# A change to a kernel

A Trainium2 kernel in raw Bass. Each change is traced through the code before it is run; then its result is given, and at the end why.

## The inputs

From the reference program:

~~~python
kernel_name = 'mk_seq_preln_d1_jaxref_r8_515cb0'
~~~

The reference program's inputs, by name, type and shape:

~~~text
L0_attn_x: float32 [8, 512, 256]
L0_attn_Wq: float32 [256, 256]
L0_attn_bq: float32 [256]
L0_attn_Wk: float32 [64, 256]
L0_attn_bk: float32 [64]
L0_attn_Wv: float32 [64, 256]
L0_attn_bv: float32 [64]
L0_attn_Wo: float32 [256, 256]
L0_attn_bo: float32 [256]
L0_ffn_gate_w: float32 [64, 256]
L0_ffn_gu_w: float32 [64, 128, 256]
L0_ffn_dp_w: float32 [64, 256, 64]
L0_ffn_sh_gate_w: float32 [64, 256]
L0_ffn_sh_up_w: float32 [64, 256]
L0_ffn_sh_down_w: float32 [256, 64]
L0_ffn_sh_gate1_w: float32 [1, 256]
~~~

## The kernel

This version passes the check below. Parts that the changes do not touch are left out, as marked.

~~~python
from contextlib import ExitStack
import numpy as np
import concourse.bass as bass
from concourse import mybir
F32 = mybir.dt.float32
F32R = mybir.dt.float32r
BF16 = mybir.dt.bfloat16
I32 = mybir.dt.int32
U32 = mybir.dt.uint32
ALU = mybir.AluOpType
ACT = mybir.ActivationFunctionType
AX = mybir.AxisListType
P = 128
BATCH, SEQ, D = 8, 512, 256
HEADS, KV_HEADS, HEAD_D = 16, 4, 16
KV_D = KV_HEADS * HEAD_D
QK_D = D + KV_D
QKV_D = D + 2 * KV_D
PAIRS_OF_HEADS = HEADS // 2
TILES = SEQ // P
TOKENS = BATCH * SEQ
ALL_TILES = TOKENS // P
KC = D // P
EXPERTS, INNER, TOP = 64, 64, 8
GU = 2 * INNER
SHARED = 2 * INNER + 1
ROUTED = TOKENS * TOP
BLOCKS = ROUTED // P + EXPERTS
ROW = D + 3 * TOP
C_IDX, C_RW, C_DST = D, D + TOP, D + 2 * TOP
EPS = 1e-5
MASKED = -1e30
SKIP = 65536.0
C_IDENT, C_MASK1, C_MASK2, C_TRI, C_PIDX = 0, P, 2 * P, 3 * P, 4 * P
C_COS = 5 * P
C_SIN = C_COS + TILES * 8
C_NSIN = C_SIN + TILES * 8
C_BQKV = C_NSIN + TILES * 8
C_BO = C_BQKV + QKV_D
C_BLK = C_BO + D
C_DSTC = C_BLK + BLOCKS
C_END = C_DSTC + ALL_TILES * TOP
def held(value):
    return max(value, 0) if isinstance(value, int) else value
def build(nc, x, const, wqkv, wo, wroute, wgu, wdp, wshd, out):
    rows_d = nc.dram_tensor("rows_d", (BLOCKS * P, ROW), F32, kind="Internal").ap()
    res_d = nc.dram_tensor("res_d", (ROUTED, D), F32, kind="Internal").ap()
    x2_d = nc.dram_tensor("x2_d", (TOKENS, D + SHARED), F32, kind="Internal").ap()
    x_v = x.rearrange("b (t p) h -> (b t) p h", p=P)
    x2_v = x2_d.rearrange("(t p) h -> t p h", p=P)
    with ExitStack() as top:
        sem = lambda n: top.enter_context(nc.semaphore(n))
        ksb = lambda n, s, d: top.enter_context(nc.sbuf_tensor(n, s, d))
        cst = ksb("cst", [P, C_END], F32)
        shd_w = ksb("shd_w", [INNER, D], F32)
        taken = ksb("taken", [EXPERTS, BLOCKS], F32)
        ident = cst[:, C_IDENT:C_IDENT + P]
        met_pe, met_dve, met_pool = sem("waits_met_pe"), sem("waits_met_dve"), sem("waits_met_pool")
        with ExitStack() as ctx:
            sb = lambda n, s, d: ctx.enter_context(nc.sbuf_tensor(n, s, d))
            ps = lambda n, s: ctx.enter_context(nc.psum_tensor(n, s, F32))
            two = lambda n, s, d: [sb(f"{n}{k}", s, d) for k in range(2)]
            wqkv_s = sb("wqkv_s", [P, KC, QKV_D], F32)
            wo_s = sb("wo_s", [P, KC, D], F32)
            wroute_s = sb("wroute_s", [P, KC, EXPERTS + SHARED], F32)
            ident_r = sb("ident_r", [P, P], F32R)
            ident_b = sb("ident_b", [P, P], BF16)
# ... lines 68 to 141 left out
            BLANKS = 8
            PIECE = BLOCKS // BLANKS
            def blanks_for(b):
                blocks = (b + 1) * SEQ * TOP // P + EXPERTS - 1
                return min(BLANKS, -(-blocks // PIECE))
            UNIT = 5
            SLOTS = PAIRS_OF_HEADS * UNIT
            PRE_AT, PRE_EVERY, PRE_PARTS = 2, 9, 11
            POST_AT, POST_EVERY, POST_PARTS = 11, 7, 8
            SCATTER_AT = 12
            def beat(steps, h, par, pre=True, main=True, behind=True, late=True):
                nxt = (h, 1) if par == 0 else (h + 1, 0)
                prv = (h, 0) if par == 1 else (h - 1, 1)
                for slot in range(SLOTS):
# ... lines 156 to 172 left out
                    steps["products"](*ago, s)
            def program(eng, steps):
                for name in ("main", "pre", "post", "route", "scatter", "products"):
                    steps.setdefault(name, lambda *a: None)
# ... lines 177 to 192 left out
            def _(sp):
                sp.dma_start(cst[:], const).then_inc(s_const, 16)
                sp.dma_start(wqkv_s[:], wqkv).then_inc(s_const, 16)
                sp.dma_start(wo_s[:], wo).then_inc(s_const, 16)
                sp.dma_start(wroute_s[:], wroute).then_inc(s_const, 16)
                sp.dma_start(shd_w[:], wshd).then_inc(s_const, 16)
                def pre(h, par, t, k):
                    tile = (h * 2 + par) * TILES + t
                    if k == -PRE_AT:
                        sp.wait_ge(s_xn, held(tile - TILES + 1))
                        sp.dma_start(xin[:, t, :], x_v[bass.ds(tile, 1)].rearrange("a p h -> p (a h)")
                                     ).then_inc(s_x[t], 16)
                def post(h, par, t, k):
                    tile = (h * 2 + par) * TILES + t
                    if k == 0:
                        sp.wait_ge(s_xb, held(tile - 1))
                        sp.dma_start(xr[t % 2][:], x_v[bass.ds(tile, 1)].rearrange("a p h -> p (a h)")
                                     ).then_inc(s_xr[t % 2], 16)
                    if k == 7:
                        sp.wait_ge(s_x2, tile + 1)
                        sp.wait_ge(s_pre, tile + 1)
                        sp.dma_start(x2_v[bass.ds(tile, 1)].rearrange("a p h -> p (a h)"), x2[t % 2][:]
                                     ).then_inc(s_x2out[t % 2], 16)
                program(sp, {"pre": pre, "post": post})
                sp.wait_ge(s_x2out[0], 16 * ALL_TILES // 2)
                sp.wait_ge(s_x2out[1], 16 * ALL_TILES // 2)
            @block.gpsimd
            def _(pool):
# ... lines 221 to 241 left out
                def pre(h, par, t, k):
                    tile, u = (h * 2 + par) * TILES + t, t % 2
                    if k == 0:
                        pool.wait_ge(s_ln1, tile + 1)
                        pool.sem_inc(met_pool)
                        pool.tensor_scalar(rstd[u][:], mv[u][:, 1:2], EPS, None, ALU.add).then_inc(s_var1, 1)
                        pool.wait_ge(s_var1, tile + 1)
                        pool.tensor_tensor(rstd[u][:], rstd[u][:], minus_half[:], ALU.pow).then_inc(s_rstd1, 1)
                    if k == 4:
# ... lines 251 to 255 left out
                        pool.tensor_tensor(rot[u][:, :, 1, :], heads[:, :, 0, :], sin(C_SIN),
                                           ALU.mult).then_inc(s_rot, 1)
                def post(h, par, t, k):
                    tile, u = (h * 2 + par) * TILES + t, t % 2
                    if k == 1:
                        pool.wait_ge(s_xr[u], 16 * ((h * 2 + par) * 2 + t // 2 + 1))
                        pool.wait_ge(s_x2, held(tile - 1))
                        pool.tensor_tensor(xb[u][:], xr[u][:], cst[:, C_BO:C_BO + D], ALU.add).then_inc(s_xb, 1)
                    if k == 3:
                        pool.wait_ge(s_ln2, tile + 1)
                        pool.sem_inc(met_pool)
                        pool.tensor_scalar(rstd2[u][:], mv2[u][:, 1:2], EPS, None, ALU.add).then_inc(s_var2, 1)
                        pool.wait_ge(s_var2, tile + 1)
                        pool.tensor_tensor(rstd2[u][:], rstd2[u][:], minus_half[:], ALU.pow).then_inc(s_rstd2, 1)
                def route(h, par, k):
                    b = h * 2 + par
                    c = lambda k, n=1: col[:, k:k + n]
                    def chained(ins, step):
                        ins.then_inc(s_pool, 1)
                        pool.wait_ge(s_pool, b * STEPS + step)
                        pool.sem_inc(met_pool)
                    STEPS = 12
# ... lines 278 to 294 left out
                    if k == 4:
                        pool.wait_ge(s_erec, b + 1)
                        pool.tensor_tensor(pay[par][:, :, C_RW:C_RW + TOP], etop[:],
                                           erec[:].to_broadcast([P, TILES, TOP]), ALU.mult).then_inc(s_rw, 1)
                    if k == 5:
                        pool.wait_ge(s_base, b + 1)
                        chained(pool.tensor_tensor(c(10), c(8), c(1), ALU.subtract), 6)
                        chained(pool.tensor_tensor(c(14), c(10), c(2), ALU.subtract), 7)
                        pool.tensor_tensor(diag[:], cst[0:EXPERTS, C_IDENT:C_IDENT + EXPERTS].unsqueeze(1)
                                           .to_broadcast([EXPERTS, 3, EXPERTS]),
                                           c(12, 3).unsqueeze(2).to_broadcast([EXPERTS, 3, EXPERTS]),
                                           ALU.mult).then_inc(s_diag, 1)
                        chained(pool.tensor_tensor(c(9), c(8), c(7), ALU.add), 8)
                        chained(pool.tensor_scalar(c(11), c(7), 0.0, c(14), ALU.is_gt, ALU.mult), 9)
# ... lines 309 to 311 left out
                    if k == 11:
                        pool.wait_ge(s_slot, b + 1)
                        pool.sem_inc(met_pool)
                        pool.tensor_scalar(slot_i[par][:], slot_f[:], -1.0, None, ALU.add).then_inc(s_sloti, 1)
                def scatter(h, par, n):
                    b = h * 2 + par
                    if n == 0:
                        pool.wait_ge(s_sloti, b + 1)
                        pool.wait_ge(s_rw, b + 1)
                        pool.sem_inc(met_pool)
                        for piece in range(blanks_for(b) if isinstance(b, int) else BLANKS):
                            pool.wait_ge(s_blank[piece], 16)
                    t, k = divmod(n, TOP)
                    pool.indirect_dma_start(
                        rows_d, bass.IndirectOffsetOnAxis(ap=slot_i[par][:, t, k:k + 1], axis=0),
                        pay[par][:, t, :], None).then_inc(s_scat[par], 16)
                program(pool, {"pre": pre, "post": post, "route": route, "scatter": scatter})
                for par in range(2):
                    pool.wait_ge(s_scat[par], 16 * TILES * TOP * BATCH // 2)
            @block.tensor
            def _(pe):
# ... lines 333 to 335 left out
                def pre(h, par, t, k):
# ... lines 337 to 350 left out
                    if k in (7, 8):
# ... lines 352 to 356 left out
                        for half in range(2):
# ... lines 358 to 362 left out
                            last.then_inc(s_split_ps, 1)
                def scores(h, par, p, bank, at, i, ab):
                    keys = (i + 1) * P
                    pe.matmul(ps1[:, bank, at:at + keys], qT[par][0:96, p, i * P:(i + 1) * P],
                              kT[par][0:96, 2 * (p // 2) + ab, 0:keys], start=True, stop=False)
                    return pe.matmul(ps1[:, bank, at + i * P:at + keys], ident_b[:], mask1[:],
                                     start=False, stop=True)
                def pass1(h, par, p, s):
                    U = (h * 2 + par) * PAIRS_OF_HEADS + p
# ... lines 372 to 391 left out
                def max_up(h, par, p, beside):
                    U = (h * 2 + par) * PAIRS_OF_HEADS + p
                    pe.wait_ge(s_msplit, U + 1)
                    if beside:
                        pe.wait_ge(s_red, 5 * U + 6)
                    for i in range(TILES):
                        last = pe.transpose(ps1[:, 0, i * P:(i + 1) * P].bitcast(F32R), mt[p % 2][:, i, :], ident_r[:])
                    last.then_inc(s_m_ps, 1)
                def scoresT(h, par, p, bank, at, kt, ab):
                    n = SEQ - kt * P
                    pe.matmul(ps2[:, bank, at:at + n], kT[par][:, 2 * (p // 2) + ab, kt * P:(kt + 1) * P],
                              qT[par][:, p, kt * P:SEQ], start=True, stop=False)
                    return pe.matmul(ps2[:, bank, at:at + P], ident_b[:], mask2[:], start=False, stop=True)
                def pass2(h, par, p, s):
                    U = (h * 2 + par) * PAIRS_OF_HEADS + p
# ... lines 407 to 418 left out
                def main(now, one, two, s):
                    if now:
                        pass1(*now, s)
                    if one and s == 1:
                        max_up(*one, now is not None)
                def products(one, two, s):
                    if s < 2 and two:
                        pass2(*two, s + 3)
                    if s >= 2 and one:
                        pass2(*one, s - 2)
                    if s >= 2 and two and two[2] % 2 == 1:
                        for kt in ((0,), (1,), (2, 3))[s - 2]:
                            pv(*two[0:2], two[2] // 2, kt)
# ... lines 432 to 509 left out
            def _(act):
# ... lines 511 to 513 left out
                def pre(h, par, t, k):
                    b = h * 2 + par
                    tile, u = b * TILES + t, t % 2
                    if k == 2:
                        act.wait_ge(s_xnT_ps, tile + 1)
                        act.wait_ge(s_qkv_ps, held(tile - 1))
                        act.copy(xnT[u][:], psp[:, 0, 0:D].rearrange("p (k n) -> p k n", k=KC)).then_inc(s_xnT, 1)
                    if k == 5:
                        act.wait_ge(s_rope, tile + 1)
# ... lines 523 to 546 left out
                def exps(h, par, p, s):
                    b = h * 2 + par
                    U = b * PAIRS_OF_HEADS + p
                    if s == 0 and p % 2 == 0:
                        act.wait_ge(s_pv, held(b * KV_HEADS + p // 2 - 1))
                    act.wait_ge(s_s2, 5 * U + s + 1)
                    act.activation(pexp[p % 4][:, s, :], ps2[:, (5 * p + s) % 2, :], ACT.Exp,
                                   scale=HEAD_D ** -0.5).then_inc(s_exp, 1)
                def main(now, one, two, s):
                    if now and isinstance(now[0], int):
                        n, off = divmod(3 * ((now[0] * 2 + now[1]) * SLOTS + now[2] * UNIT + s), SLOTS)
                        if n < BLANKS and off < 3:
                            act.dma_start(blanks[n], blank[:].unsqueeze(1).to_broadcast([P, PIECE, ROW])
                                          ).then_inc(s_blank[n], 16)
                    if s == 1 and one:
                        h, par, p = one
                        act.wait_ge(s_m_ps, (h * 2 + par) * PAIRS_OF_HEADS + p + 1)
                        act.copy(qT[par][96:128, p, :], ps1[96:128, 0, :].bitcast(F32R)).then_inc(s_m, 1)
                    if s == 0 and two and two[2] in (2, 4, 6):
                        take_o(*two[0:2], two[2] // 2 - 1)
                def products(one, two, s):
                    if s < 2 and two:
                        exps(*two, s + 3)
                    if s >= 2 and one:
                        exps(*one, s - 2)
                def take_o(h, par, g):
                    b = h * 2 + par
                    act.wait_ge(s_pv, b * KV_HEADS + g + 1)
                    act.wait_ge(s_o_ps, held(TILES * (b - 1)))
                    act.copy(oT[par][:, g, :], psv[:]).then_inc(s_oT, 1)
                def post(h, par, t, k):
                    tile, u = (h * 2 + par) * TILES + t, t % 2
                    if t == 0 and k == -1:
                        take_o(h, par, KV_HEADS - 1)
                    if k == 2:
                        act.wait_ge(s_yT_ps, tile + 1)
                        act.copy(yT[u][:], psq[:, 0:D].rearrange("p (k n) -> p k n", k=KC)).then_inc(s_yT, 1)
                    if k == 5:
                        act.wait_ge(s_x2T_ps, tile + 1)
                        act.copy(x2T[u][:], psq[:, 0:D].rearrange("p (k n) -> p k n", k=KC)).then_inc(s_x2T, 1)
                    if k == 6:
                        act.wait_ge(s_pre_ps, tile + 1)
                        act.copy(logit[par][:, t, :], psq[:, 0:EXPERTS])
                        act.wait_ge(s_x2out[u], held(16 * ((h * 2 + par) * 2 + t // 2)))
                        act.copy(x2[u][:, D:D + SHARED], psq[:, EXPERTS:EXPERTS + SHARED]).then_inc(s_pre, 1)
                def route(h, par, k):
                    b = h * 2 + par
                    if k == 1:
                        act.wait_ge(s_shift, b + 1)
                        act.activation(etop[:], etop[:], ACT.Exp).then_inc(s_etop, 1)
                    if k == 8:
                        act.wait_ge(s_rank_ps, b + 1)
                        act.copy(thd[:], psq[:, 384:512].rearrange("p (a e) -> p a e", a=2)).then_inc(s_thd, 1)
                program(act, {"pre": pre, "main": main, "products": products, "post": post, "route": route})
            @block.vector
            def _(dve):
# ... lines 603 to 606 left out
                dve.tensor_copy(mask2[:], cst[:, C_MASK2:C_MASK2 + P])
                dve.tensor_copy(tri_b[:], cst[:, C_TRI:C_TRI + P]).then_inc(s_conv, 1)
                dve.wait_ge(s_memset, 2)
                def pre(h, par, t, k):
# ... lines 611 to 617 left out
                    if k == 1:
# ... lines 619 to 621 left out
                        dve.tensor_scalar(xn[u][:], xin[:, t, :], mv[u][:, 0:1], rstd[u][:], ALU.subtract,
                                          ALU.mult).then_inc(s_xn, 1)
                    if k == 3:
                        dve.wait_ge(s_qkv_ps, tile + 1)
                        dve.wait_ge(s_rot, held(tile - 1))
                        dve.wait_ge(s_v, held(tile - 1))
                        dve.tensor_tensor(qkv[u][:], psp[:, 1, 0:QKV_D], cst[:, C_BQKV:C_BQKV + QKV_D],
                                          ALU.add).then_inc(s_qkv, 1)
                    if k == 4:
                        dve.wait_ge(s_qkv, tile + 1)
                        dve.wait_ge(s_hi, held(tile - 1))
                        dve.tensor_tensor(rope[u][:], qkv[u][:, 0:QK_D].rearrange("p (n a d) -> p n a d", a=2, d=8),
                                          cst[:, C_COS + 8 * t:C_COS + 8 * t + 8].unsqueeze(1).unsqueeze(1)
                                          .to_broadcast([P, QK_D // 16, 2, 8]), ALU.mult).then_inc(s_cosd, 1)
                    if k == 5:
                        dve.wait_ge(s_cosd, tile + 1)
                        dve.wait_ge(s_rot, tile + 1)
                        dve.tensor_tensor(rope[u][:], rope[u][:], rot[u][:], ALU.add).then_inc(s_rope, 1)
                    if k == 6:
                        dve.wait_ge(s_hi, tile + 1)
# ... lines 642 to 649 left out
                def main(now, one, two, s):
# ... lines 651 to 653 left out
                    U, u = (h * 2 + par) * PAIRS_OF_HEADS + p, p % 2
                    def largest(tile, bank, at, n, heads):
                        src = ps1[:, bank, at:at + n]
                        if len(heads) == 2:
                            src = src.rearrange("p (a n) -> p a n", a=2)
                        return dve.tensor_reduce(nmax[u][:, tile, heads[0]:heads[-1] + 1], src, AX.X, ALU.max,
                                                 negate=True)
# ... lines 661 to 674 left out
                def post(h, par, t, k):
                    b = h * 2 + par
                    tile, u = b * TILES + t, t % 2
                    if k == 0:
# ... lines 679 to 683 left out
                        dve.tensor_tensor(yb[u][:].rearrange("p (n d) -> p n d", d=HEAD_D), heads[:, :, 0:HEAD_D],
                                          rden[u][:].unsqueeze(2).to_broadcast([P, HEADS, HEAD_D]),
                                          ALU.mult).then_inc(s_y, 1)
                    if k == 3:
                        dve.wait_ge(s_att_ps, tile + 1)
                        dve.wait_ge(s_xb, tile + 1)
                        dve.wait_ge(s_x2out[u], held(16 * (b * 2 + t // 2)))
                        dve.tensor_tensor(x2[u][:, 0:D], psq[:, 0:D], xb[u][:], ALU.add).then_inc(s_x2, 1)
                        dve.wait_ge(s_x2, tile + 1)
                        dve.bn_stats(stat2[u][:], x2[u][:, 0:D]).then_inc(s_stat2, 1)
# ... lines 694 to 696 left out
                    if k == 4:
# ... lines 698 to 701 left out
                        dve.tensor_scalar(pay[par][:, t, 0:D], x2[u][:, 0:D], mv2[u][:, 0:1], rstd2[u][:],
                                          ALU.subtract, ALU.mult).then_inc(s_x2n, 1)
                    if k == 7:
                        dve.wait_ge(s_pre, tile + 1)
# ... lines 706 to 715 left out
                def route(h, par, k):
                    b = h * 2 + par
                    if k == 1:
                        dve.wait_ge(s_cnt_ps, b + 1)
                        dve.tensor_tensor(col[:, 4:5], psq[0:EXPERTS, 0:1], col[:, 0:1], ALU.add).then_inc(s_cnt, 1)
                    if k == 2:
                        dve.wait_ge(s_etop, b + 1)
                        dve.tensor_reduce(esum[:].rearrange("p t a -> p (t a)"), etop[:], AX.X,
                                          ALU.add).then_inc(s_esum, 1)
                        dve.wait_ge(s_esum, b + 1)
                        dve.reciprocal(erec[:], esum[:]).then_inc(s_erec, 1)
                    if k == 4:
                        dve.wait_ge(s_base_ps, b + 1)
                        dve.tensor_tensor(col[:, 8:9], psq[0:EXPERTS, 0:1], col[:, 3:4], ALU.add).then_inc(s_tk, 1)
                        dve.wait_ge(s_tk, 4 * b + 1)
                        dve.tensor_tensor(col[:, 3:4], psq[0:EXPERTS, 1:2], col[:, 3:4], ALU.add).then_inc(s_base, 1)
                    if k == 8:
                        dve.wait_ge(s_pool, 12 * b + 8)
# ... lines 734 to 739 left out
                    if k == 9:
                        dve.wait_ge(s_thd, b + 1)
                        rank = psq[:, 0:TILES * EXPERTS].rearrange("p (t e) -> p t e", e=EXPERTS)
                        wide = lambda a: thd[:, a, :].unsqueeze(1).to_broadcast([P, TILES, EXPERTS])
                        dve.tensor_tensor(place[:], rank, wide(0), ALU.is_ge).then_inc(s_pl, 1)
                        dve.wait_ge(s_pl, 4 * b + 1)
                        dve.tensor_tensor(place[:], place[:], wide(1), ALU.mult).then_inc(s_pl, 1)
                        dve.wait_ge(s_pl, 4 * b + 2)
                        dve.tensor_tensor(place[:], rank, place[:], ALU.add).then_inc(s_pl, 1)
                        dve.wait_ge(s_pl, 4 * b + 3)
                        dve.tensor_tensor(place[:], place[:], chosen[:], ALU.mult).then_inc(s_pl, 1)
                    if k == 10:
                        dve.wait_ge(s_pl, 4 * b + 4)
                        dve.sem_inc(met_dve)
                        for t in range(TILES):
                            last = dve.max(slot_f[:, t, :], place[:, t, :])
                        last.then_inc(s_slot, 1)
                program(dve, {"pre": pre, "main": main, "post": post, "route": route})
        with ExitStack() as ctx:
            sb = lambda n, s, d: ctx.enter_context(nc.sbuf_tensor(n, s, d))
            ps = lambda n, s: ctx.enter_context(nc.psum_tensor(n, s, F32))
            wgu_s = sb("wgu_s", [P, EXPERTS * KC * GU], F32)
            wdp_s = sb("wdp_s", [P, EXPERTS * D], F32)
            owner = sb("owner", [P, BLOCKS], F32)
            woff = sb("woff", [1, BLOCKS], I32)
            pidx_neg = sb("pidx_neg", [EXPERTS, P], F32)
            R = 4
            xg = sb("xg", [P, 2 * R, ROW], F32)
            xT = sb("xT", [P, 2, KC, P], F32)
            sg = sb("sg", [P, 2, INNER], F32)
            inner = sb("inner", [P, 2, P], F32)
            innerT = sb("innerT", [P, 2, P], F32)
            y = sb("y", [P, R, D], F32)
            hit = sb("hit", [P, 2, R, TOP], F32)
            hits = sb("hits", [P, 2, R, 2, TOP], F32)
            picked = sb("picked", [P, 2, R, 2], F32)
            dst_i = sb("dst_i", [P, 2 * R], I32)
            psA = ps("psA", [P, 2, SEQ])
            psB = ps("psB", [P, 2, SEQ])
            psC = ps("psC", [P, 2, SEQ])
            psD = ps("psD", [P, 2, SEQ])
            (e_w, e_neg, e_own_ps, e_own, e_woff, e_a_ps, e_a, e_b_ps, e_sg, e_in, e_c_ps, e_c, e_d_ps, e_d,
             e_hit, e_hits, e_pick, e_dst, e_zero) = [sem(n) for n in (
                 "weights_in pidx_negated owner_psum owner_ready woff_ready xgT_psum xgT_ready gu_psum silu_ready "
                 "inner_ready innerT_psum innerT_ready down_psum yrow_ready hit_ready hits_ready picked_ready "
                 "dst_ready zeros").split()]
            e_x = [sem(f"xg_in{k}") for k in range(2 * R)]
            e_out = [sem(f"y_out{k}") for k in range(R)]
            ROUNDS = BLOCKS // (2 * R)
            block = ctx.enter_context(nc.Block())
            def rounds(eng, *stages):
                def blocks(n, ks):
                    for k in ks:
                        for behind, stage in stages:
                            back = k < behind
                            if isinstance(n, int) and not 0 <= n * (2 * R) + k - behind < BLOCKS:
                                continue
                            stage(n - 1 if back else n, (k - behind) % (2 * R))
                blocks(0, range(2 * R))
                with eng.Fori(1, ROUNDS) as n:
                    blocks(n, range(2 * R))
                blocks(ROUNDS, range(max(behind for behind, _ in stages)))
            @block.sync
            def _(sp):
                half = EXPERTS * KC * GU // 2
                sp.dma_start(wgu_s[:, 0:half], wgu[:, 0:half]).then_inc(e_w, 16)
                sp.dma_start(wgu_s[:, half:], wgu[:, half:]).then_inc(e_w, 16)
                sp.dma_start(wdp_s[0:INNER, :], wdp).then_inc(e_w, 16)
                rows_v = rows_d.rearrange("(j p) r -> j p r", p=P)
                def load(n, k):
                    j = n * (2 * R) + k
                    sp.wait_ge(e_a_ps, held(j - 2 * R + 1))
                    sp.wait_ge(e_pick, held(n * 2 - 1 + k // R))
                    sp.wait_ge(e_in, held(j - 2 * R + 1))
                    sp.dma_start(xg[:, k, :], rows_v[bass.ds(j, 1)].rearrange("a p r -> p (a r)")
                                 ).then_inc(e_x[k], 16)
                rounds(sp, (0, load))
            @block.vector
            def _(dve):
                dve.tensor_scalar(pidx_neg[:], cst[0:EXPERTS, C_PIDX:C_PIDX + P], -1.0, None,
                                  ALU.mult).then_inc(e_neg, 1)
                dve.wait_ge(e_own_ps, 1)
                dve.tensor_copy(owner[:], psA[:, 0, 0:BLOCKS]).then_inc(e_own, 1)
                dve.wait_ge(e_own, 1)
                dve.tensor_scalar(woff[:], owner[0:1, :], float(KC * GU), None, ALU.mult).then_inc(e_woff, 1)
                def pick(n, k):
                    if k % R != 0:
                        return
                    j, m = n * (2 * R) + k, k // R
                    q = n * 2 + m
                    for r in range(R):
                        dve.wait_ge(e_x[k + r], 16 * (n + 1))
                    own = owner[:, bass.ds(j, R)].unsqueeze(2).to_broadcast([P, R, TOP])
                    dve.tensor_tensor(hit[:, m], xg[:, k:k + R, C_IDX:C_IDX + TOP], own,
                                      ALU.is_equal).then_inc(e_hit, 1)
                    dve.wait_ge(e_hit, q + 1)
                    dve.tensor_tensor(hits[:, m], xg[:, k:k + R, C_RW:C_RW + 2 * TOP].rearrange(
                        "p r (a k) -> p r a k", a=2), hit[:, m].unsqueeze(2).to_broadcast([P, R, 2, TOP]),
                        ALU.mult).then_inc(e_hits, 1)
                    dve.wait_ge(e_hits, q + 1)
                    dve.tensor_reduce(picked[:, m], hits[:, m], AX.X, ALU.add).then_inc(e_pick, 1)
                    dve.wait_ge(e_pick, q + 1)
                    for r in range(R):
                        dve.wait_ge(e_out[r], held(16 * (q - 1)))
                    dve.tensor_scalar(dst_i[:, k:k + R], picked[:, m, :, 1], SKIP, None, ALU.add).then_inc(e_dst, 1)
                def gated(n, k):
                    j = n * (2 * R) + k
                    dve.wait_ge(e_sg, j + 1)
                    dve.wait_ge(e_c_ps, held(j - 1))
                    dve.scalar_tensor_tensor(out=inner[:, k % 2, 0:INNER], in0=sg[:, k % 2, :],
                                             scalar=picked[:, k // R, k % R, 0:1], in1=psB[:, k % 2, INNER:GU],
                                             op0=ALU.mult, op1=ALU.mult).then_inc(e_in, 1)
                def innerT_copy(n, k):
                    j = n * (2 * R) + k
                    dve.wait_ge(e_c_ps, j + 1)
                    dve.wait_ge(e_d_ps, held(j - 1))
                    dve.tensor_copy(innerT[:, k % 2, :], psC[:, k % 2, 0:P]).then_inc(e_c, 1)
                rounds(dve, (2, innerT_copy), (1, gated), (0, pick))
            @block.scalar
            def _(act):
                def xT_copy(n, k):
                    j = n * (2 * R) + k
                    act.wait_ge(e_a_ps, j + 1)
                    act.wait_ge(e_b_ps, held(j - 1))
                    act.copy(xT[:, k % 2], psA[:, k % 2, 0:D].rearrange("p (k n) -> p k n", k=KC)).then_inc(e_a, 1)
                def silu(n, k):
                    j = n * (2 * R) + k
                    act.wait_ge(e_b_ps, j + 1)
                    act.wait_ge(e_in, held(j - 1))
                    act.activation(sg[:, k % 2, :], psB[:, k % 2, 0:INNER], ACT.Silu).then_inc(e_sg, 1)
                def y_copy(n, k):
                    j = n * (2 * R) + k
                    act.wait_ge(e_d_ps, j + 1)
                    act.wait_ge(e_out[k % R], held(16 * (n * 2 + k // R)))
                    act.copy(y[:, k % R, :], psD[:, k % 2, 0:D]).then_inc(e_d, 1)
                rounds(act, (0, xT_copy), (1, silu), (3, y_copy))
            @block.tensor
            def _(pe):
                pe.wait_ge(e_neg, 1)
                pe.matmul(psA[:, 0, 0:BLOCKS], pidx_neg[:], taken[:], start=True, stop=True).then_inc(e_own_ps, 1)
                pe.wait_ge(e_woff, 1)
                pe.wait_ge(e_w, 48)
                pe.wait_ge(e_zero, 2)
                def offset(j):
                    return pe.value_load(woff[0:1, bass.ds(j, 1)], min_val=0, max_val=(EXPERTS - 1) * D)
                def turn_x(n, k):
                    j = n * (2 * R) + k
                    pe.wait_ge(e_x[k], 16 * (n + 1))
                    pe.wait_ge(e_a, held(j - 1))
                    for c in range(KC):
                        last = pe.transpose(psA[:, k % 2, c * P:(c + 1) * P], xg[:, k, c * P:(c + 1) * P], ident)
                    last.then_inc(e_a_ps, 1)
                def gate_up(n, k):
                    j = n * (2 * R) + k
                    off = offset(j)
                    pe.wait_ge(e_a, j + 1)
                    pe.wait_ge(e_in, held(j - 1))
                    for c in range(KC):
                        last = pe.matmul(psB[:, k % 2, 0:GU], xT[:, k % 2, c, :], wgu_s[:, bass.ds(off + c * GU, GU)],
                                         start=(c == 0), stop=(c == KC - 1))
                    last.then_inc(e_b_ps, 1)
                def turn_inner(n, k):
                    j = n * (2 * R) + k
                    pe.wait_ge(e_in, j + 1)
                    pe.wait_ge(e_c, held(j - 1))
                    pe.transpose(psC[:, k % 2, 0:P], inner[:, k % 2, :], ident).then_inc(e_c_ps, 1)
                def down(n, k):
                    j = n * (2 * R) + k
                    off = offset(j)
                    pe.wait_ge(e_c, j + 1)
                    pe.wait_ge(e_d, held(j - 1))
                    pe.matmul(psD[:, k % 2, 0:D], innerT[:, k % 2, :], wdp_s[:, bass.ds(off, D)],
                              start=True, stop=True).then_inc(e_d_ps, 1)
                rounds(pe, (0, turn_x), (1, gate_up), (2, turn_inner), (3, down))
            @block.gpsimd
            def _(pool):
                pool.memset(inner[:], 0.0).then_inc(e_zero, 1)
                pool.wait_ge(e_zero, 1)
                pool.memset(wdp_s[INNER:P, :], 0.0).then_inc(e_zero, 1)
                def scatter(n, k):
                    j = n * (2 * R) + k
                    pool.wait_ge(e_dst, n * 2 + k // R + 1)
                    pool.wait_ge(e_d, j + 1)
                    pool.sem_inc(met_pool)
                    pool.indirect_dma_start(
                        res_d, bass.IndirectOffsetOnAxis(ap=dst_i[:, k:k + 1], axis=0), y[:, k % R, :], None,
                        bounds_check=ROUTED - 1, oob_is_err=False).then_inc(e_out[k % R], 16)
                rounds(pool, (0, scatter))
                for r in range(R):
                    pool.wait_ge(e_out[r], 16 * BLOCKS // R)
        with ExitStack() as ctx:
            sb = lambda n, s, d: ctx.enter_context(nc.sbuf_tensor(n, s, d))
            ps = lambda n, s: ctx.enter_context(nc.psum_tensor(n, s, F32))
            R = 4
            yk = sb("yk", [P, R, TOP, D], F32)
            xs = sb("xs", [P, R, D + SHARED], F32)
            gate = sb("gate", [P, 2, INNER], F32)
            sgate = sb("sgate", [P, 2, 1], F32)
            sh = sb("sh", [P, 2, INNER], F32)
            shT = sb("shT", [INNER, 2, P], F32)
            acc = sb("acc", [P, 2, D], F32)
            acc2 = sb("acc2", [P, 2, D], F32)
            fin = sb("fin", [P, 2, D], F32)
            psS = ps("psS", [P, 2, SEQ])
            psY = ps("psY", [P, 2, SEQ])
            (c_gate, c_sh, c_t_ps, c_t, c_y_ps, c_acc, c_acc2, c_fin) = [sem(n) for n in (
                "gate_ready sh_ready shT_psum shT_ready shdown_psum sum_ready sum2_ready fin_ready").split()]
            c_in = [sem(f"yk_in{k}") for k in range(R)]
            c_out = [sem(f"fin_out{k}") for k in range(2)]
            block = ctx.enter_context(nc.Block())
            def tiles(eng, step):
                step(0)
                with eng.Fori(1, ALL_TILES // R) as n:
                    step(n)
            @block.sync
            def _(sp):
                res_v = res_d.rearrange("(t p k) h -> t p k h", p=P, k=TOP)
                def step(n):
                    for k in range(R):
                        j = n * R + k
                        sp.wait_ge(c_acc, held(j - R + 1))
                        sp.wait_ge(c_acc2, held(j - R + 1))
                        sp.dma_start(yk[:, k], res_v[bass.ds(j, 1)].rearrange("a p k h -> p (a k) h")
                                     ).then_inc(c_in[k], 16)
                        sp.dma_start(xs[:, k], x2_v[bass.ds(j, 1)].rearrange("a p h -> p (a h)")
                                     ).then_inc(c_in[k], 16)
                tiles(sp, step)
            @block.scalar
            def _(act):
                out_v = out.rearrange("b (t p) h -> (b t) p h", p=P)
                def step(n):
                    for k in range(R):
                        j = n * R + k
                        act.wait_ge(c_in[k], 32 * (n + 1))
                        act.wait_ge(c_sh, held(j - 1))
                        act.activation(gate[:, k % 2, :], xs[:, k, D:D + INNER], ACT.Silu)
                        act.activation(sgate[:, k % 2, :], xs[:, k, D + 2 * INNER:D + SHARED],
                                       ACT.Sigmoid).then_inc(c_gate, 1)
                        act.wait_ge(c_t_ps, j + 1)
                        act.wait_ge(c_y_ps, held(j - 1))
                        act.copy(shT[:, k % 2, :], psS[0:INNER, k % 2, 0:P]).then_inc(c_t, 1)
                        act.wait_ge(c_fin, j + 1)
                        act.dma_start(out_v[bass.ds(j, 1)].rearrange("a p h -> p (a h)"), fin[:, k % 2, :]
                                      ).then_inc(c_out[k % 2], 16)
                tiles(act, step)
                for k in range(2):
                    act.wait_ge(c_out[k], 16 * ALL_TILES // 2)
            @block.tensor
            def _(pe):
                def step(n):
                    for k in range(R):
                        j = n * R + k
                        pe.wait_ge(c_sh, j + 1)
                        pe.wait_ge(c_t, held(j - 1))
                        pe.sem_inc(met_pe)
                        pe.transpose(psS[0:INNER, k % 2, 0:P], sh[:, k % 2, :], ident).then_inc(c_t_ps, 1)
                        pe.wait_ge(c_t, j + 1)
                        pe.wait_ge(c_fin, held(j - 1))
                        pe.matmul(psY[:, k % 2, 0:D], shT[:, k % 2, :], shd_w[:], start=True,
                                  stop=True).then_inc(c_y_ps, 1)
                tiles(pe, step)
            @block.vector
            def _(dve):
                def step(n):
                    for k in range(R):
                        j = n * R + k
                        dve.wait_ge(c_gate, j + 1)
                        dve.wait_ge(c_t_ps, held(j - 1))
                        dve.scalar_tensor_tensor(out=sh[:, k % 2, :], in0=gate[:, k % 2, :],
                                                 scalar=sgate[:, k % 2, :], in1=xs[:, k, D + INNER:D + 2 * INNER],
                                                 op0=ALU.mult, op1=ALU.mult).then_inc(c_sh, 1)
                        dve.wait_ge(c_in[k], 32 * (n + 1))
                        dve.tensor_reduce(acc[:, k % 2, :], yk[:, k].rearrange("p k h -> p h k"), AX.X,
                                          ALU.add).then_inc(c_acc, 1)
                        dve.wait_ge(c_acc, j + 1)
                        dve.tensor_tensor(acc2[:, k % 2, :], acc[:, k % 2, :], xs[:, k, 0:D], ALU.add
                                          ).then_inc(c_acc2, 1)
                        dve.wait_ge(c_acc2, j + 1)
                        dve.wait_ge(c_y_ps, j + 1)
                        dve.wait_ge(c_out[k % 2], held(16 * (n * 2 + k // 2)))
                        dve.tensor_tensor(fin[:, k % 2, :], psY[:, k % 2, 0:D], acc2[:, k % 2, :],
                                          ALU.add).then_inc(c_fin, 1)
                tiles(dve, step)
def constants():
    c = np.zeros((P, C_END), np.float32)
    p = np.arange(P)
    c[:, C_IDENT:C_IDENT + P] = np.eye(P)
    c[:, C_MASK1:C_MASK1 + P] = np.where(p[None, :] > p[:, None], MASKED, 0.0)
    c[:, C_MASK2:C_MASK2 + P] = np.where(p[:, None] > p[None, :], MASKED, 0.0)
    c[:, C_TRI:C_TRI + P] = p[:, None] < p[None, :]
    c[:, C_PIDX:C_PIDX + P] = p[:, None]
    i = np.arange(1, HEAD_D // 2 + 1, dtype=np.float32)
    thetas = np.float32(10000.0) ** (np.float32(-2.0) * (i - np.float32(1.0)) / np.float32(HEAD_D))
    ang = np.arange(1, SEQ + 1, dtype=np.float32)[:, None] * thetas.astype(np.float32)
    for at, table in ((C_COS, np.cos(ang)), (C_SIN, np.sin(ang)), (C_NSIN, -np.sin(ang))):
        c[:, at:at + TILES * 8] = table.astype(np.float32).reshape(TILES, P, 8).transpose(1, 0, 2).reshape(P, -1)
    c[:, C_BLK:C_BLK + BLOCKS] = P * np.arange(BLOCKS)
    token = np.arange(ALL_TILES)[None, :, None] * P + p[:, None, None]
    c[:, C_DSTC:C_END] = (token * TOP + np.arange(TOP) - SKIP).reshape(P, -1)
    return c
def kernel(**inputs):
    import concourse.bacc as _bacc
    from concourse.bass_utils import run_bass_kernel_spmd as _run
    a = {k.replace("L0_", ""): np.asarray(v) for k, v in inputs.items()}
    def rows(w):
        return np.ascontiguousarray(w.T.reshape(KC, P, -1).transpose(1, 0, 2))
    const = constants()
    const[:, C_BQKV:C_BQKV + QKV_D] = np.concatenate([a["attn_bq"], a["attn_bk"], a["attn_bv"]])[None, :]
    const[:, C_BO:C_BO + D] = a["attn_bo"][None, :]
    arrays = {
        "x_in": a["attn_x"],
        "const_in_d": const,
        "wqkv_in": rows(np.concatenate([a["attn_Wq"], a["attn_Wk"], a["attn_Wv"]])),
        "wo_in": rows(a["attn_Wo"]),
        "wroute_in": rows(np.concatenate([a["ffn_gate_w"], a["ffn_sh_gate_w"], a["ffn_sh_up_w"],
                                          a["ffn_sh_gate1_w"]])),
        "wgu_in": np.ascontiguousarray(
            a["ffn_gu_w"].reshape(EXPERTS, GU, KC, P).transpose(3, 0, 2, 1).reshape(P, -1)),
        "wdp_in": np.ascontiguousarray(a["ffn_dp_w"].transpose(2, 0, 1).reshape(INNER, -1)),
        "wshd_in": np.ascontiguousarray(a["ffn_sh_down_w"].T),
    }
    nc = _bacc.Bacc("TRN2", target_bir_lowering=False, num_devices=1)
    args = []
    for name, v in arrays.items():
        arrays[name] = np.ascontiguousarray(v)
        args.append(nc.dram_tensor(name, v.shape, mybir.dt.from_np(v.dtype), kind="ExternalInput").ap())
    args.append(nc.dram_tensor("out_d", (BATCH, SEQ, D), F32, kind="ExternalOutput").ap())
    build(nc, *args)
    r = _run(nc, [arrays], core_ids=[0])
    return r.results[0]["out_d"]
~~~

## The check

Each version is built for the chip and then run in the instruction-level simulator with its race detector on. The run must end, and the outputs must be finite and agree with the reference within bounds. A version can fail by a data race, a semaphore race, a deadlock, NaN or inf, wrong values, a read of memory that it has not written, or a refusal by the build. The simulator fills memory that was never written with NaN and refuses most reads of bytes that still belong to an earlier tile.

## Change 1, to the kernel above

~~~diff
--- before.py
+++ after.py
@@ -769,7 +769,7 @@
             sg = sb("sg", [P, 2, INNER], F32)
             inner = sb("inner", [P, 2, P], F32)
             innerT = sb("innerT", [P, 2, P], F32)
-            y = sb("y", [P, R, D], F32)
+            y = sb("y", [P, 2 * R, D], F32)
             hit = sb("hit", [P, 2, R, TOP], F32)
             hits = sb("hits", [P, 2, R, 2, TOP], F32)
             picked = sb("picked", [P, 2, R, 2], F32)
@@ -784,7 +784,7 @@
                  "inner_ready innerT_psum innerT_ready down_psum yrow_ready hit_ready hits_ready picked_ready "
                  "dst_ready zeros").split()]
             e_x = [sem(f"xg_in{k}") for k in range(2 * R)]
-            e_out = [sem(f"y_out{k}") for k in range(R)]
+            e_out = [sem(f"y_out{k}") for k in range(2 * R)]
             ROUNDS = BLOCKS // (2 * R)
             block = ctx.enter_context(nc.Block())
             def rounds(eng, *stages):
@@ -792,11 +792,13 @@
                     for k in ks:
                         for behind, stage in stages:
                             back = k < behind
-                            if isinstance(n, int) and not 0 <= n * (2 * R) + k - behind < BLOCKS:
+                            if (isinstance(n, int) and not 0 <= n * (2 * R) + k - behind < BLOCKS
+                                    and stage.__name__ != "load_offsets"):
                                 continue
                             stage(n - 1 if back else n, (k - behind) % (2 * R))
                 blocks(0, range(2 * R))
-                with eng.Fori(1, ROUNDS) as n:
+                blocks(1, range(2 * R))
+                with eng.Fori(2, ROUNDS) as n:
                     blocks(n, range(2 * R))
                 blocks(ROUNDS, range(max(behind for behind, _ in stages)))
             @block.sync
@@ -838,9 +840,13 @@
                         ALU.mult).then_inc(e_hits, 1)
                     dve.wait_ge(e_hits, q + 1)
                     dve.tensor_reduce(picked[:, m], hits[:, m], AX.X, ALU.add).then_inc(e_pick, 1)
-                    dve.wait_ge(e_pick, q + 1)
+                def destine(n, k):
+                    if k % R != 0:
+                        return
+                    m = k // R
+                    dve.wait_ge(e_pick, n * 2 + m + 1)
                     for r in range(R):
-                        dve.wait_ge(e_out[r], held(16 * (q - 1)))
+                        dve.wait_ge(e_out[k + r], 16 * n)
                     dve.tensor_scalar(dst_i[:, k:k + R], picked[:, m, :, 1], SKIP, None, ALU.add).then_inc(e_dst, 1)
                 def gated(n, k):
                     j = n * (2 * R) + k
@@ -854,7 +860,7 @@
                     dve.wait_ge(e_c_ps, j + 1)
                     dve.wait_ge(e_d_ps, held(j - 1))
                     dve.tensor_copy(innerT[:, k % 2, :], psC[:, k % 2, 0:P]).then_inc(e_c, 1)
-                rounds(dve, (2, innerT_copy), (1, gated), (0, pick))
+                rounds(dve, (2, innerT_copy), (1, gated), (3, destine), (0, pick))
             @block.scalar
             def _(act):
                 def xT_copy(n, k):
@@ -870,8 +876,8 @@
                 def y_copy(n, k):
                     j = n * (2 * R) + k
                     act.wait_ge(e_d_ps, j + 1)
-                    act.wait_ge(e_out[k % R], held(16 * (n * 2 + k // R)))
-                    act.copy(y[:, k % R, :], psD[:, k % 2, 0:D]).then_inc(e_d, 1)
+                    act.wait_ge(e_out[k], 16 * n)
+                    act.copy(y[:, k, :], psD[:, k % 2, 0:D]).then_inc(e_d, 1)
                 rounds(act, (0, xT_copy), (1, silu), (3, y_copy))
             @block.tensor
             def _(pe):
@@ -880,8 +886,16 @@
                 pe.wait_ge(e_woff, 1)
                 pe.wait_ge(e_w, 48)
                 pe.wait_ge(e_zero, 2)
-                def offset(j):
-                    return pe.value_load(woff[0:1, bass.ds(j, 1)], min_val=0, max_val=(EXPERTS - 1) * D)
+                offsets = {}
+                def load_offsets(n, k):
+                    if k == 0:
+                        first = -3 if not isinstance(n, int) or n > 0 else 0
+                        count = (0 if isinstance(n, int) and n == ROUNDS else 2 * R) - first
+                        _, values = nc.values_load_multi_w_load_instructions(
+                            woff[0:1, bass.ds(n * (2 * R) + first, count)], engines=(mybir.EngineType.PE,),
+                            min_val=0, max_val=(EXPERTS - 1) * D)
+                        for at in range(count):
+                            offsets[first + at] = values[at]
                 def turn_x(n, k):
                     j = n * (2 * R) + k
                     pe.wait_ge(e_x[k], 16 * (n + 1))
@@ -891,7 +905,7 @@
                     last.then_inc(e_a_ps, 1)
                 def gate_up(n, k):
                     j = n * (2 * R) + k
-                    off = offset(j)
+                    off = offsets[k - 2 * R if k >= 2 * R - 1 else k]
                     pe.wait_ge(e_a, j + 1)
                     pe.wait_ge(e_in, held(j - 1))
                     for c in range(KC):
@@ -905,12 +919,12 @@
                     pe.transpose(psC[:, k % 2, 0:P], inner[:, k % 2, :], ident).then_inc(e_c_ps, 1)
                 def down(n, k):
                     j = n * (2 * R) + k
-                    off = offset(j)
+                    off = offsets[k - 2 * R if k >= 2 * R - 3 else k]
                     pe.wait_ge(e_c, j + 1)
                     pe.wait_ge(e_d, held(j - 1))
                     pe.matmul(psD[:, k % 2, 0:D], innerT[:, k % 2, :], wdp_s[:, bass.ds(off, D)],
                               start=True, stop=True).then_inc(e_d_ps, 1)
-                rounds(pe, (0, turn_x), (1, gate_up), (2, turn_inner), (3, down))
+                rounds(pe, (0, load_offsets), (0, turn_x), (1, gate_up), (2, turn_inner), (3, down))
             @block.gpsimd
             def _(pool):
                 pool.memset(inner[:], 0.0).then_inc(e_zero, 1)
@@ -922,11 +936,11 @@
                     pool.wait_ge(e_d, j + 1)
                     pool.sem_inc(met_pool)
                     pool.indirect_dma_start(
-                        res_d, bass.IndirectOffsetOnAxis(ap=dst_i[:, k:k + 1], axis=0), y[:, k % R, :], None,
-                        bounds_check=ROUTED - 1, oob_is_err=False).then_inc(e_out[k % R], 16)
+                        res_d, bass.IndirectOffsetOnAxis(ap=dst_i[:, k:k + 1], axis=0), y[:, k, :], None,
+                        bounds_check=ROUTED - 1, oob_is_err=False).then_inc(e_out[k], 16)
                 rounds(pool, (0, scatter))
-                for r in range(R):
-                    pool.wait_ge(e_out[r], 16 * BLOCKS // R)
+                for k in range(2 * R):
+                    pool.wait_ge(e_out[k], 16 * ROUNDS)
         with ExitStack() as ctx:
             sb = lambda n, s, d: ctx.enter_context(nc.sbuf_tensor(n, s, d))
             ps = lambda n, s: ctx.enter_context(nc.psum_tensor(n, s, F32))
~~~

### Trace

1. Hunks in order.
 - `y` grows from `[P, R, D]` to `[P, 2 * R, D]`, so 4096 to 8192 bytes per partition.
 - `e_out` grows from 4 to 8 semaphores.
 - `rounds` exempts `load_offsets` from the range skip, adds a peeled `blocks(1, ...)`, and starts the loop at 2.
 - `pick` loses `dve.wait_ge(e_pick, q + 1)`, the `e_out` waits and the write of `dst_i`. A new stage `destine` takes these.
 - The DVE stage list gains `(3, destine)`.
 - `y_copy` and `scatter` use slot `k` and `e_out[k]`, with count `16 * n`.
 - PE replaces `offset(j)` by a batched `load_offsets` of `woff` into a dict `offsets`, read by `gate_up` and `down`.
 - The closing Pool wait becomes `16 * ROUNDS` on 8 semaphores.

2. Sizes. `BLOCKS` = 4096*8/128 + 64 = 320, and `ROUNDS` = 40. The second phase holds 65536 for `wgu_s`, 65536 for `wdp_s`, 8960 for `xg`, 8192 for `y` and about 8.5 KB of small buffers. The outer constants add about 10 KB. That is near 167 KB, against the roughly 208 KiB that the Trainium skill's SBUF page gives as usable. Space closes. Four more semaphores are few, though the full list is in omitted lines.

3. `rounds` by hand. A stage that is `behind` receives block `(k - behind) % 8`, of round n-1 when k < behind. Round 0 skips negative blocks. Rounds 0 and 1 are integers, the loop covers 2 to 39, and the tail is round 40 at positions 0 to 2. Every block from 0 to 319 is visited once per stage. DVE's tail is now three positions instead of two. At position 0 `destine(39, 5)` returns on `k % R != 0`, and so do the other two, while `innerT_copy` at position 2 would be block 320 and is skipped. The coverage is right.

4. Are the offsets the right blocks?
 - Round 0 loads `first = 0`, count 8, keys 0 to 7.
 - A middle round loads `first = -3`, count 11, so blocks 8n-3 to 8n+7 under keys -3 to 7.
 - Round 40 loads count 0+3 = 3, blocks 317 to 319, inside `woff`'s 320 columns.
 - `gate_up` at position 0 has k=7 and takes key -1; positions 1 to 7 take 0 to 6.
 - `down` at positions 0, 1, 2 has k=5, 6, 7 and takes -3, -2, -1; then k=0 to 4 takes its own key.
 
 `load_offsets` is first in the stage list, so each key is refreshed before use in each round. `pe.wait_ge(e_woff, 1)` precedes the loads. The maximum 63*256 plus 256 columns reaches 16384, the width of both weight buffers. How the builder assigns the 11 registers is not shown; nothing printed speaks against it.

5. Could `e_out[k]` be met by the wrong scatter? `y_copy(n, k)` waits `16 * n`, which is the completion of scatters 0 to n-1 in that slot. `scatter(n, k)` waits `pool.wait_ge(e_d, j + 1)`, which this `y_copy` raises, so no later scatter can help fill the count. `destine(n, k)` waits the same number on its four slots, and `scatter(n, ...)` needs `e_dst` at `n * 2 + k // R + 1`, raised by that `destine`. One scatter per semaphore is in flight, as the Trainium skill's DMA page demands of a shared count. The last value is 16*40 = 640 on each semaphore, matching the closing wait. `dst_i` and `y` are both safe from being overwritten early.

6. Does the later `destine` close a cycle? `destine(n, 4)` at position 7 needs scatters (n-1, 4..7), so `y_copy(n-1, 7)`, which is ACT's position 2 of round n. That needs `down(n-1, 7)` at PE position 2, which needs `innerT_copy(n-1, 7)` at DVE position 1. PE position 2 also passes `turn_inner(n, 0)`, needing `gated(n, 0)`, again DVE position 1. All of them lie before position 7. `destine(n, 0)` at position 3 needs only blocks (n-1, 0..3), finished at ACT position 6 of the earlier round. No cycle appears.

7. Does `picked` survive until `destine`? `pick(n, 0)` writes half 0 at position 0, and `destine(n, 0)` reads it at position 3. The next write is in round n+1. Half 1 is written at position 4, and read at position 7 and by `gated(n, 7)` at position 0 of the next round, before position 4. No half is recycled before its readers are issued.

8. The removed wait `dve.wait_ge(e_pick, q + 1)` had a second customer. `gated` reads `scalar=picked[:, k // R, k % R, 0:1]`. Formerly that wait stood on DVE at the end of `pick`, before any `gated` of the group. Now the wait stands in `destine`, at position 3. `gated(n, 0)` runs at position 1, `gated(n, 1)` at position 2, and `gated(n, 2)` at position 3 ahead of `destine` in the list. Which line orders these reads after `dve.tensor_reduce(picked[:, m], ...)`?

9. Round 0 by hand. Position 0: `pick(0, 0)` issues the hit and hits operations with their waits, then the reduce, which raises `e_pick` to 1 at completion. Position 1: `innerT_copy` is block -1 and `destine` is block -2, both skipped. `gated(0, 0)` waits `e_sg` at 1 and `e_c_ps` at 0, then reads `picked[:, 0, 0, 0:1]`. It is the very next DVE datapath instruction after the reduce.

10. Could `e_sg` carry the order indirectly? `silu(0, 0)` waits `e_b_ps` 1 and `e_in` 0. `gate_up(0, 0)` waits `e_a` 1 and `e_in` 0; `xT_copy(0, 0)` waits `e_a_ps` 1; `turn_x(0, 0)` waits `e_x[0]`, raised by the load. `load(0, 0)` waits only values of 0. Nothing in this chain waits on `e_pick`. In a middle round `load(n, 0)` waits `e_pick` at 2n-1, which is `pick(n-1, 0)`, not this one. The intervening `innerT_copy(n-1, 7)` waits on PE counts only, equally free of `pick(n, 0)`. For half 1, `gated(n, 4)` at position 5 has the same gap: the `e_pick` wait of 2n+2 comes at position 7.

11. Does queue order on DVE close it? The Trainium skill's VectorE page states that the drain does not make a same-engine read after write safe, and measures precisely this form: a statistic from `tensor_reduce` used as the next operation's per-partition scalar is read stale without a semaphore. The neighbouring code waits on its own `e_hit` and `e_hits` for the same reason. The pair write `picked`, read `picked` is therefore unordered.

12. Weighing. Slots, offsets, counts and waits of the scatter path hold. The lost `e_pick` wait leaves `gated` reading `picked` unordered from the first block on, in every round, and a race detector should meet it at `gated(0, 0)`. Stale or unwritten values might also follow, but the missing order exists on every schedule. The forecast is a data race on `picked` in SBUF; the remaining doubt is whether the detector takes program order on one engine as enough.

Verdict before the run: it fails with a data race (chance of passing: 13 in 100).

### Result

The version failed with a data race.

~~~text
RaceCondition: Single-core race (core 0)
READ(picked) without proper synchronization with prior op WRITE(picked) which is DVE instruction #1315, but this READ is only synchronized with DVE instructions through #1314.
Prior Instruction I-11006 : DVE TensorReduce wait:S[hits_ready]>=1 out=[dt.float32@picked_set:[[16, 128], [1, 8]]] in=[dt.float32@hits_set:[[128, 128], [8, 8], [1, 8]]] op=AluOpType.add axis=AxisListType.X  update:S[picked_ready]++1
Current Instruction I-11009 : DVE TensorScalarPtr wait:S[innerT_psum]>=0 out=[dt.float32@inner_set:[[256, 128], [1, 64]]] in=[dt.float32@sg_set:[[128, 128], [1, 64]], dt.float32@picked_set:[[16, 128], [1, 1]], dt.float32@psB_set+64:[[1024, 128], [1, 64]]] op0=AluOpType.mult reverse0=False op1=AluOpType.mult reverse1=False apply_transpose=False is_tensor_scalar_addr=False is_scalar_tensor_tensor=True is_tensor_tensor_scan=False negate_second_output=False  update:S[inner_ready]++1
~~~

## Trying a fix

Steps 8 to 10 found it: WRITE(picked), #1315, is the reduce in `pick`; the READ is `gated`'s scalar, synchronized only through #1314. A repair can place an `e_pick` wait before each read. Putting it in `gated` covers both halves and keeps `destine` deferred.

~~~diff
--- before.py
+++ after.py
@@ -851,4 +851,5 @@
                 def gated(n, k):
                     j = n * (2 * R) + k
+                    dve.wait_ge(e_pick, n * 2 + k // R + 1)
                     dve.wait_ge(e_sg, j + 1)
                     dve.wait_ge(e_c_ps, held(j - 1))
~~~

At `gated(n, k)` exactly `n * 2 + k // R + 1` reduces have been issued: `gated(n, 3)` precedes `pick(n, 4)`, and `gated(n, 7)` precedes `pick(n + 1, 0)`. The wait is therefore reachable and cannot be filled by a later reduce. No storage is added. Earlier reads precede the `e_hit` and `e_hits` waits of the pick that overwrites their half. The remaining risk is a fault in the batched offsets or the eight output slots that the early stop hid. Chance of passing: 86 in 100.

The patched version passed the check.

The pass confirms that the `e_pick` wait in `gated` cures the fault, and the feared fault in the offsets or output slots did not appear; the patched version was not run on a chip. The patch only shortens the gap between the reduce and its wait, which now stands before the group's first `gated`: the `e_out` waits and the write of `dst_i` stay deferred. The `e_pick` wait in `destine` now repeats a count that DVE has already met.

## Why change 1 failed

In the first kernel the `e_pick` wait stood in `pick` right after the reduce, before any `gated` of the group. It therefore protected the reads in `gated` as well as the write of `dst_i`.

The deciding rule is on the Trainium skill's VectorE page: order on one engine does not make a read after write safe.

On a chip the page measured stale scalars in this form. It adds that one intervening DVE op removed the effect, which `innerT_copy` supplies in later rounds but not before block 0. Whether `e_sg` always arrives late enough there is not run.

The trace in hindsight. Step 8 decided it: it asked who else relied on the removed wait. Steps 9 and 10 fixed the pair and excluded an indirect order through `e_sg`, and step 11 brought the right rule. These steps hold.

The counts hold on recounting: 320 blocks, 40 rounds, 11 offsets in a middle round, 640 on each `e_out`, about 166,880 bytes of SBUF.

The failing run settles the doubt in step 12, since the checker does not accept program order on DVE. It also shows that the build accepted the 11 loaded values of step 4 and the four added semaphores of step 2, both left open there. The patched version then ran to its end with the offsets, slots and counts of steps 4 to 6 unchanged, so the race hid no second fault that the check could find.

To carry over. When a wait moves with one consumer of a buffer into a later stage, list every other reader of that buffer, those on the writer's own engine included, and find the wait that now stands between the write and each of them.
